# A change to a kernel

A Trainium2 kernel in raw Bass. Each change is traced through the code before it is run; then its result is given, and at the end why.

## The inputs

From the reference program:

~~~python
kernel_name = 'mk_conv_preact_d2_conv_nchw256_r2_c597e8'
~~~

The reference program's inputs, by name, type and shape:

~~~text
x: float32 [4, 128, 112, 112]
L0_conv_ln_gamma: float32 [128]
L0_conv_ln_beta: float32 [128]
L0_conv_w_qkv: float32 [384, 128]
L0_conv_b_qkv: float32 [384]
L0_conv_w_out: float32 [128, 128]
L0_conv_b_out: float32 [128]
L1_conv_Wqkv: float32 [128, 384]
L1_conv_bqkv: float32 [384]
L1_conv_dw_w: float32 [128, 1, 3, 3]
L1_conv_dw_b: float32 [128]
L1_conv_Wproj: float32 [128, 128]
L1_conv_bproj: float32 [128]
L1_conv_bn1_g: float32 [128]
L1_conv_bn1_b: float32 [128]
L1_conv_bn1_m: float32 [128]
L1_conv_bn1_v: float32 [128]
L1_conv_alpha1: float32 [1]
L1_conv_Wfc1: float32 [128, 1024]
L1_conv_bfc1: float32 [1024]
L1_conv_Wfc2: float32 [1024, 128]
L1_conv_bfc2: float32 [128]
L1_conv_bn2_g: float32 [128]
L1_conv_bn2_b: float32 [128]
L1_conv_bn2_m: float32 [128]
L1_conv_bn2_v: float32 [128]
L1_conv_alpha2: float32 [1]
~~~

## The kernel

This version passes the check below. Parts that the changes do not touch are left out, as marked.

~~~python
from contextlib import ExitStack
import numpy as np
import concourse.bass as bass
# ... lines 4 to 9 stand in the diff
P = 128
NIMG, C, H, W = 4, 128, 112, 112
HW = H * W
WIN, NH, HD = 8, 8, 16
STRIP_ROWS = WIN
STRIPS = H // STRIP_ROWS
STRIP = STRIP_ROWS * W
GROUP_PAIRS = (4, 3)
GROUP_FIRST = (0, 4)
GROUPS = 2 * STRIPS
QUADS = 4
VCOLS = 2 * (HD + 1)
BLOCK_ROWS = 4
BLOCK = BLOCK_ROWS * W
# ... lines 24 to 30 stand in the diff
GN_EPS, LN_EPS, BN_EPS = 1e-5, 1e-5, 1e-5
VEC = ["gamma", "beta", "bq", "bk", "bout", "dwb", "bproj", "g1", "b1", "m1", "v1", "a1", "bfc2",
       "g2", "b2", "m2", "v2", "a2", "mask_lo", "mask_hi", "bv", "blq"]
NVEC = len(VEC)
WMATS = ["wq", "wk", "wv", "wout", "lwq", "lwk", "lwv", "wproj"]
CMATS = ["ident", "gmat", "cmask", "bias_lk", "bias_lv"]
def build(nc, x_d, vec_d, fc1b_d, dw_d, wm_d, cm_d, w1_d, w2_d, sel_d, out_d):
    with ExitStack() as ctx:
        def sb(name, shape, dt=F32, stack=ctx):
            return stack.enter_context(nc.sbuf_tensor(name, shape, dt))
        def sem(name):
            return ctx.enter_context(nc.semaphore(name))
        ximg = sb("ximg", [P, HW])
        vec = sb("vec", [P, NVEC])
        fc1b = sb("fc1b", [P, NF])
# ... lines 46 to 55 stand in the diff
        par = sb("par", [P, 16])
        gstats = sb("gstats", [P, GROUPS, 6])
# ... lines 58 to 60 left out
        gcoef = sb("gcoef", [P, 4])
        ctxt = sb("ctxt", [P, P])
# ... lines 63 to 65 left out
        def v(name, n=1):
            k = VEC.index(name)
            return vec[:, k:k + n]
        def wmat(name):
            return wm[:, WMATS.index(name), :]
        def cmat(name):
            return cm[:, CMATS.index(name), :]
        PAR = ["bq_s", "bk_lo", "bk_hi", "s1", "B1", "cb", "s2", "B2", "r1", "r2"]
        def par_(name):
            k = PAR.index(name)
            return par[:, k:k + 1]
# ... lines 77 to 89 left out
        rden = sb("rden", [P, 2, 4, 8], F32, stack_b)
        oh = sb("oh", [P, 2, 512], F32, stack_b)
# ... lines 92 to 113 stand in the diff
        par_sq = sem("par_sq")
        par_chain = sem("par_chain")
        par_ready = sem("par_ready")
        cb_mm = sem("cb_mm")
        gst_ready = sem("gst_ready")
# ... lines 119 to 152 left out
        ot_ready = sem("ot_ready")
        out_mm = sem("out_mm")
# ... lines 155 to 176 stand in the diff
        y_ready = sem("y_ready")
        y_stored = [sem(f"y_stored{n}") for n in range(2)]
        NCONST = 8
        def windows(s, gg):
            w0, n = 2 * GROUP_FIRST[gg], 2 * GROUP_PAIRS[gg]
            a = ximg[:, bass.ds(s * STRIP, STRIP)]
# ... lines 183 to 186 left out
        def group_loop(eng, i, step, prologue, epilogue):
            prologue(i * GROUPS)
            def strip(s, g0):
                for gg in range(2):
                    def near(k, g=g0 + gg if g0 is not None else None):
                        return g is None or 0 <= g + k < GROUPS
                    step(i * GROUPS + s * 2 + gg, s, gg, near)
            strip(0, 0)
            with eng.Fori(1, STRIPS - 1) as s:
                strip(s, None)
# ... lines 197 to 238 stand in the diff
            for bb in range(2):
                sp.wait_ge(y_stored[bb], 16 * NIMG * STRIPS)
        @block.gpsimd
        def _(pool):
            g = nc.gpsimd
            g.memset(neghalf[:], -0.5).then_inc(ones_set, 1)
# ... lines 245 to 251 stand in the diff
            def gn_coef(n):
                pool.wait_ge(gvar_ready, n + 1)
                hold(pool)
                g.tensor_tensor(gcoef[:, 0:1], gdev[:, 1:2], neghalf[:, 0:1], ALU.pow).then_inc(grs_ready, 1)
                pool.wait_ge(grs_ready, n + 1)
                hold(pool)
# ... lines 258 to 270 left out
            def residual(G, s, gg):
# ... lines 272 to 274 left out
                g.tensor_tensor(xw, xw, by_window(ob[:, gg, :], gg), ALU.add).then_inc(x1_ready, 1)
            def step(G, s, gg, near):
                if near(-2):
                    residual(G - 2, s - 1, gg)
                if near(2):
                    ln_rstd(G + 2, gg)
            def epilogue(G0):
                for gg in range(2):
                    residual(G0 + GROUPS - 2 + gg, STRIPS - 1, gg)
# ... lines 284 to 300 stand in the diff
                act.wait_ge(xnt_mm, G + 1)
                a.activation(xn[:, gg, 0:n], bank[5][:, 0:n], ACT.Identity, bias=v("beta"),
                             scale=v("gamma")).then_inc(xn_ready, 1)
            def qk_evac(G, gg):
                n = P * GROUP_PAIRS[gg]
                act.wait_ge(q_mm, G + 1)
                for j in range(QUADS):
                    r = slice(32 * j, 32 * j + 32)
                    m = a.activation(qbd[r, gg, 0:n // 64, j, :],
                                     bank[4][r, 0:n].rearrange("p (w q) -> p w q", q=64), ACT.Identity,
                                     bias=par_("bq_s")[r], scale=float(HD) ** -0.5)
# ... lines 312 to 314 left out
                a.activation(kx[:, gg, 0:n // 64, 0, :], kp, ACT.Identity, bias=par_("bk_lo"),
                             scale=v("mask_lo"))
                a.activation(kx[:, gg, 0:n // 64, 1, :], kp, ACT.Identity, bias=par_("bk_hi"),
                             scale=v("mask_hi")).then_inc(k_ready, 1)
# ... lines 319 to 325 left out
            def ot_evac(G, gg):
                n = P * GROUP_PAIRS[gg]
                act.wait_ge(ot_mm, G + 1)
                a.activation(ot[:, gg, 0:n], bank[4][:, 0:n], ACT.Identity, bias=v("bv")).then_inc(ot_ready, 1)
# ... lines 330 to 338 left out
            def step(G, s, gg, near):
                if near(-2):
                    act.wait_ge(lnrs_ready, G + 1)
                    ob_evac(G - 2, gg)
                if near(1):
                    qk_evac(G + 1, 1 - gg)
                exps(G, gg)
                if near(2):
                    xn_evac(G + 2, gg)
                if near(-1):
                    ot_evac(G - 1, 1 - gg)
            def epilogue(G0):
                act.wait_ge(x1_ready, G0 + GROUPS - 2)
                ob_evac(G0 + GROUPS - 2, 0)
                ot_evac(G0 + GROUPS - 1, 1)
# ... lines 354 to 397 stand in the diff
            d.tensor_tensor(par_("bk_lo"), v("bk"), v("mask_lo"), ALU.mult)
# ... lines 399 to 405 stand in the diff
                    d.memset(vx[64 * s:64 * s + 64, b, :, :, c:c + 1], 1.0)
            dve.wait_ge(par_chain, 2)
            d.tensor_tensor(par_("r1"), par_("r1"), v("g1"), ALU.mult)
            d.tensor_tensor(par_("r2"), par_("r2"), v("g2"), ALU.mult).then_inc(par_chain, 1)
            dve.wait_ge(par_chain, 3)
            d.tensor_tensor(par_("B1"), v("m1"), par_("r1"), ALU.mult)
            d.tensor_tensor(par_("B2"), v("m2"), par_("r2"), ALU.mult)
            d.tensor_tensor(par_("s1"), par_("r1"), v("a1"), ALU.add)
            d.tensor_tensor(par_("s2"), par_("r2"), v("a2"), ALU.add).then_inc(par_chain, 1)
            dve.wait_ge(par_chain, 4)
            d.tensor_tensor(par_("B1"), v("b1"), par_("B1"), ALU.subtract)
# ... lines 417 to 422 stand in the diff
                hold(dve)
                d.bn_aggr(mv[:], gstats[:]).then_inc(gmv_ready, 1)
# ... lines 425 to 427 left out
                d.tensor_tensor(gdev[:, 0:1], mv[:, 0:1], gmv[:, 0:1], ALU.subtract).then_inc(gdev1, 1)
                dve.wait_ge(gdev1, n * 2 + 2)
                d.tensor_tensor(gdev[:, 0:1], gdev[:, 0:1], gdev[:, 0:1], ALU.mult).then_inc(gdev_ready, 1)
                dve.wait_ge(gvar_mm, n + 1)
                d.scalar_tensor_tensor(gdev[:, 1:2], bank[7][:, 2:3], GN_EPS, gmv[:, 1:2], ALU.add,
                                       ALU.add).then_inc(gvar_ready, 1)
            def gn_apply(G, s, gg):
                d.tensor_scalar(by_window(xg[:, gg, :], gg), windows(s, gg), gcoef[:, 0:1],
                                gcoef[:, 1:2], ALU.mult, ALU.add).then_inc(xg_ready, 1)
# ... lines 437 to 454 left out
            def v_evac(G, gg):
                n = GROUP_PAIRS[gg]
                dve.wait_ge(v_mm, G + 1)
                for w2 in range(2):
                    for s in range(2):
                        src = bank[4][64 * w2:64 * w2 + 64, 0:P * n]\
                            .rearrange("p (t j s d) -> p t j s d", j=QUADS, s=2, d=HD)[:, :, :, s, :]
                        dst = vx[64 * s:64 * s + 64, gg, w2:2 * n:2, :, (HD + 1) * s:(HD + 1) * s + HD]
# ... lines 463 to 479 left out
            def normalise(G, gg, h):
# ... lines 481 to 483 left out
                d.reciprocal(rden[:, gg, 2 * h:2 * h + k, :], src[:, :, :, HD]).then_inc(rden_ready, 1)
                dve.wait_ge(rden_ready, G * 2 + 1 + h)
                r = rden[:, gg, 2 * h:2 * h + k, :].unsqueeze(3).to_broadcast([P, k, 8, HD])
                dst = oh[:, gg, 2 * P * h:2 * P * h + P * k].rearrange("p (t e c) -> p t e c", e=8, c=HD)
                d.tensor_tensor(dst, src[:, :, :, 0:HD], r, ALU.mult).then_inc(oh_ready, 1)
# ... lines 489 to 497 left out
            def strip_stats(s, G):
                dve.wait_ge(x1_ready, G)
                for h in range(2):
                    src = ximg[:, bass.ds(s * STRIP + h * BLOCK, BLOCK)]
                    m = d.bn_stats(gstats[:, bass.ds(s * 2 + h, 1), :].rearrange("p a c -> p (a c)"), src)
                return m
            def step(G, s, gg, near):
                if near(2):
                    gn_apply(G + 2, s + 1, gg)
                maxima(G, gg)
                if near(-1):
                    normalise(G - 1, 1 - gg, 0)
                mt_evac(G, gg)
                if near(-1):
                    normalise(G - 1, 1 - gg, 1)
                if near(2):
                    ln_stats(G + 2, gg)
                if near(1):
                    cast_qk(G + 1, 1 - gg)
                if near(2):
                    ln_norm(G + 2, gg)
                if near(1):
                    v_evac(G + 1, 1 - gg)
                if gg == 1 and near(-2):
                    strip_stats(s - 1, G - 1)
            def epilogue(G0):
# ... lines 524 to 536 stand in the diff
                group_loop(dve, i, step, prologue, epilogue)
# ... lines 538 to 597 stand in the diff
            tr = nc.tensor.transpose
# ... lines 599 to 604 stand in the diff
                pe.wait_ge(gdev_ready, n + 1)
                mm(bank[7][:, 2:3], cmat("gmat"), gdev[:, 0:1], start=True, stop=True).then_inc(gvar_mm, 1)
            def ln_transpose(G, gg):
                pe.wait_ge(xg_ready, G + 1)
                for t in range(GROUP_PAIRS[gg]):
                    m = tr(bank[5][:, P * t:P * t + P], xg[:, gg, P * t:P * t + P], cmat("ident"))
# ... lines 611 to 616 left out
            def project_q(G, gg):
                n = P * GROUP_PAIRS[gg]
                pe.wait_ge(xn_ready, G + 1)
                mm(bank[4][:, 0:n], wmat("wq"), xn[:, gg, 0:n], start=True, stop=True).then_inc(q_mm, 1)
            def project_k(G, gg):
                n = P * GROUP_PAIRS[gg]
                mm(bank[5][:, 0:n], wmat("wk"), xn[:, gg, 0:n], start=True, stop=True).then_inc(k_mm, 1)
# ... lines 624 to 663 left out
            def out_project(G, gg):
                n = P * GROUP_PAIRS[gg]
                pe.wait_ge(ot_ready, G + 1)
                mm(bank[5][:, 0:n], wmat("wout"), ot[:, gg, 0:n], start=True, stop=True).then_inc(out_mm, 1)
# ... lines 668 to 676 left out
            def step(G, s, gg, near):
                ng = 1 - gg
                if near(-1):
                    pe.wait_ge(prob_ready, G)
                score_rows(G, gg)
                if near(1):
                    pe.wait_ge(xn_ready, G + 2)
                if near(-2):
                    out_project(G - 2, gg)
                if near(1):
                    if not near(-2):
                        pe.wait_ge(v_ready, G + 1)
                    project_q(G + 1, ng)
                    if near(-2):
                        pe.wait_ge(ob_ready, G - 1)
                    project_k(G + 1, ng)
                if near(-1):
                    pe.wait_ge(prob_ready, G)
                    pe.wait_ge(v_ready, G)
                    if near(-2):
                        pe.wait_ge(oh_ready, G * 2 - 2)
                    attend(G - 1, ng, 0)
                if near(1):
                    pe.wait_ge(q_ready, G + 2)
                else:
                    pe.wait_ge(ot_ready, G - 1)
                transpose_maxima(G, gg)
                if near(-1):
                    attend(G - 1, ng, 1)
                if near(2):
                    pe.wait_ge(k_ready, G + 2)
                    ln_transpose(G + 2, gg)
                pe.wait_ge(mt_ready, G + 1)
                score_cols(G, gg, 0)
                if near(1):
                    project_v(G + 1, ng)
                score_cols(G, gg, 1)
                if near(2):
                    ln_back(G + 2, gg)
                if near(-1):
                    if near(1):
                        pe.wait_ge(v_ready, G + 2)
                    out_transpose(G - 1, ng)
# ... lines 720 to 728 left out
            with pe.Fori(0, NIMG) as i:
                group_norm(i * 2)
# ... lines 731 to 813 stand in the diff
    eye = np.eye(P, dtype=np.float32)
# ... lines 815 to 817 left out
    cmask = (head[:, None] == head[None, :]).astype(np.float32) * np.float32(HD ** -0.5)
# ... lines 819 to 823 left out
def kernel(**inputs):
# ... lines 825 to 827 left out
    eye, gmat, cmask, sel, mask_lo, mask_hi = _constants()
# ... lines 829 to 870 left out
~~~

## The check

Each version is built for the chip and then run in the instruction-level simulator with its race detector on. The run must end, and the outputs must be finite and agree with the reference within bounds. A version can fail by a data race, a semaphore race, a deadlock, NaN or inf, wrong values, a read of memory that it has not written, or a refusal by the build. The simulator fills memory that was never written with NaN and refuses most reads of bytes that still belong to an earlier tile. The race detector takes semaphore waits and drains, with what follows from them, as order. Queue order serves between TensorE's matmuls and transposes, except in the row-tile case below; on another engine it does not order a compute instruction's write after an earlier compute instruction's read, whatever the distance. It also counts as data races, when nothing orders them, two engines on one PSUM bank and 32-partition quadrant, reads included; two matmuls from different row tiles of one tiling mode into one bank and quadrant; and two Pool instructions in which different Q7 cores both read or both write the same 16 partitions, the cores being counted from each operand's start partition. A wait on an engine's compute instruction covers its earlier compute instructions. Most reads of SBUF or PSUM bytes last written under another tensor's name are refused, padding included.

## Change 1, to the kernel above

~~~diff
--- before.py
+++ after.py
@@ -4,6 +4,7 @@
 from concourse import mybir
 F32 = mybir.dt.float32
 BF16 = mybir.dt.bfloat16
+F32R = mybir.dt.float32r
 ALU = mybir.AluOpType
 ACT = mybir.ActivationFunctionType
 AX = mybir.AxisListType
@@ -24,7 +25,12 @@
 BLOCKS = H // BLOCK_ROWS
 CM = 1024
 NF = CM // P
+QUADS_D = BLOCKS // 4
+Q_AT = 3
+FC2_LAG = 4
+CTX_LAG = 2
 QW = W + 2
+RING = 4 * BLOCK_ROWS + 2
 KV_TILES = STRIP // P
 KV_CHUNKS = ((0, 2), (2, 2), (4, 2), (6, 1))
 TAPS = [(dy, dx) for dy in range(3) for dx in range(3)]
@@ -46,10 +52,12 @@
         dw = sb("dw", [P, 9])
         wm = sb("wm", [P, len(WMATS), P])
         cm = sb("cm", [P, len(CMATS), P])
-        w1 = sb("w1", [P, CM])
-        w2 = sb("w2", [P, NF, P])
+        w1s = [sb(f"w1_{n}", [P, CM], F32R) for n in ("hi", "lo")]
+        w2s = [sb(f"w2_{n}", [P, NF, P], F32R) for n in ("hi", "lo")]
+        lws = [sb(f"lw_{n}", [P, 3, P], F32R) for n in ("hi", "lo")]
+        mtaps = [sb(f"mtap_{n}", [P, 9, P], F32R) for n in ("hi", "lo")]
+        qring = [sb(f"qring_{n}", [P, RING, QW], F32R) for n in ("hi", "lo")]
         wp9 = sb("wp9", [P, 9, P])
-        mtap = sb("mtap", [P, 9, P])
         ident16 = sb("ident16", [P, P], BF16)
         sel16 = sb("sel16", [32, 16, P], BF16)
         neghalf = sb("neghalf", [P, 4])
@@ -92,22 +100,35 @@
         ot = sb("ot", [P, 2, 512], F32, stack_b)
         ob = sb("ob", [P, 2, 512], F32, stack_b)
         stack_b.close()
-        stack_c = ctx.enter_context(ExitStack())
-        qimg = sb("qimg", [P, (H + 2) * QW], F32, stack_c)
-        tst = sb("tst", [P, 2, STRIP], F32, stack_c)
-        kv = sb("kv", [P, 2, 2, 2, P], F32, stack_c)
-        krel = sb("krel", [P, 2, 2, P], F32, stack_c)
-        tb = sb("tb", [P, BLOCK], F32, stack_c)
-        zb = sb("zb", [P, BLOCK], F32, stack_c)
-        t1 = sb("t1", [P, 2, BLOCK], F32, stack_c)
-        hb = sb("hb", [P, NF, BLOCK], F32, stack_c)
-        sel_f = hb[0:32, :, :].rearrange("p a b -> p (a b)")[:, 0:16 * P]
-        z2 = sb("z2", [P, BLOCK], F32, stack_c)
-        z3 = sb("z3", [P, BLOCK], F32, stack_c)
-        yb = sb("yb", [P, 2, BLOCK], F32, stack_c)
+        stack_c = ExitStack()
+        tfull = sb("tfull", [P, 2, STRIP], F32, stack_c)
+        tsth = sb("tsth", [P, 2, STRIP], F32R, stack_c)
+        tstl = sb("tstl", [P, 2, STRIP], F32R, stack_c)
+        kv = sb("kv", [P, 4, 2, 2, P], F32, stack_c)
+        krel = sb("krel", [P, 4, 2, P], F32, stack_c)
+        stack_c.close()
+        stack_s = ExitStack()
+        w1f = sb("w1f", [P, CM], F32, stack_s)
+        w2f = sb("w2f", [P, NF, P], F32, stack_s)
+        sel_f = sb("sel_f", [32, 16 * P], F32, stack_s)
+        stack_s.close()
+        tf = sb("tf", [P, 4, BLOCK])
+        tbh = sb("tbh", [P, 2, BLOCK], F32R)
+        tbl = sb("tbl", [P, 2, BLOCK], F32R)
+        qf = sb("qf", [P, BLOCK])
+        zb = sb("zb", [P, BLOCK])
+        t1 = sb("t1", [P, 2, BLOCK])
+        t1h = sb("t1h", [P, BLOCK], F32R)
+        t1l = sb("t1l", [P, BLOCK], F32R)
+        hf = sb("hf", [P, 2, BLOCK])
+        hh = sb("hh", [P, NF, BLOCK], F32R)
+        hl = sb("hl", [P, NF, BLOCK], F32R)
+        z2 = sb("z2", [P, BLOCK])
+        z3 = sb("z3", [P, BLOCK])
+        yb = sb("yb", [P, 2, BLOCK])
         bank = [ctx.enter_context(nc.psum_tensor(f"bank{n}", [P, 512], F32)) for n in range(8)]
         consts_loaded = sem("consts_loaded")
-        x_loaded = sem("x_loaded")
+        x_loaded = [sem(f"x_loaded{n}") for n in range(2)]
         ones_set = sem("ones_set")
         waits_passed = sem("waits_passed")
         consts_cast = sem("consts_cast")
@@ -155,22 +176,34 @@
         ob_ready = sem("ob_ready")
         x1_ready = sem("x1_ready")
         pad_ready = sem("pad_ready")
-        tst_ready = sem("tst_ready")
+        tfull_ready = sem("tfull_ready")
+        tsth_ready = sem("tsth_ready")
+        tstl_ready = sem("tstl_ready")
+        tf_ready = sem("tf_ready")
+        tbh_ready = sem("tbh_ready")
+        tbl_ready = sem("tbl_ready")
         lq_mm = sem("lq_mm")
-        lq_ready = sem("lq_ready")
+        qh_ready = sem("qh_ready")
+        ql_ready = sem("ql_ready")
+        weights_hi = sem("weights_hi")
+        weights_lo = sem("weights_lo")
         kv_mm = sem("kv_mm")
         kv_ready = sem("kv_ready")
         krel_ready = sem("krel_ready")
         ctx_mm = sem("ctx_mm")
         ctxt_ready = sem("ctxt_ready")
         mtap_mm = sem("mtap_mm")
-        mtap_ready = sem("mtap_ready")
-        tb_ready = sem("tb_ready")
+        mtaph_ready = sem("mtaph_ready")
+        mtapl_ready = sem("mtapl_ready")
         conv_mm = sem("conv_mm")
         zb_ready = sem("zb_ready")
         t1_ready = sem("t1_ready")
+        t1h_ready = sem("t1h_ready")
+        t1s_ready = sem("t1s_ready")
         h_mm = sem("h_mm")
-        h_ready = sem("h_ready")
+        hf_ready = sem("hf_ready")
+        hh_ready = sem("hh_ready")
+        hl_ready = sem("hl_ready")
         ff_mm = sem("ff_mm")
         z2_ready = sem("z2_ready")
         t2_ready = sem("t2_ready")
@@ -197,42 +230,55 @@
             strip(STRIPS - 1, GROUPS - 2)
             epilogue(i * GROUPS)
         def block_loop(eng, i, step):
-            def strip(s):
-                for bb in range(2):
-                    step(i * BLOCKS + s * 2 + bb, s, s * 2 + bb, bb,
-                         isinstance(s, int) and s == STRIPS - 1 and bb == 1)
-            strip(0)
-            with eng.Fori(1, STRIPS - 1) as s:
-                strip(s)
-            strip(STRIPS - 1)
+            def four(h, b0):
+                for u in range(4):
+                    def near(k, b=b0 + u if b0 is not None else None):
+                        return b is None or 0 <= b + k < BLOCKS
+                    step(i * BLOCKS + h * 4 + u, h * 2 + u // 2, h * 4 + u, u, near)
+            four(0, 0)
+            with eng.Fori(1, QUADS_D - 1) as h:
+                four(h, None)
+            four(QUADS_D - 1, BLOCKS - 4)
+        def ring_rows(u):
+            return slice(1 + BLOCK_ROWS * u, 1 + BLOCK_ROWS * (u + 1))
+        def ring_copies(u, prev, after):
+            return ([(RING - 1, 0)] if u == 0 and prev else []) + \
+                   ([(0, BLOCK_ROWS - 1)] if u == 3 and after else [])
         def hold(eng):
             eng.sem_inc(waits_passed, 1)
         block = ctx.enter_context(nc.Block())
         @block.sync
         def _(sp):
             for dst, src in ((vec, vec_d), (fc1b, fc1b_d), (dw, dw_d), (wm, wm_d), (cm, cm_d),
-                             (w1, w1_d), (w2, w2_d), (sel_f, sel_d)):
-                sp.dma_start(dst[:] if dst is not sel_f else sel_f, src).then_inc(consts_loaded, 16)
+                             (w1f, w1_d), (w2f, w2_d), (sel_f, sel_d)):
+                sp.dma_start(dst[:], src).then_inc(consts_loaded, 16)
             for s in range(STRIPS):
+                if s >= 2:
+                    sp.wait_ge(x_loaded[s % 2], 16 * (s // 2))
                 sp.dma_start(ximg[:, s * STRIP:(s + 1) * STRIP],
-                             x_d[0, :, s * STRIP:(s + 1) * STRIP]).then_inc(x_loaded, 16)
+                             x_d[0, :, s * STRIP:(s + 1) * STRIP]).then_inc(x_loaded[s % 2], 16)
             def store(i, b, bb, B):
                 sp.wait_ge(y_ready, B + 1)
                 sp.dma_start(out_d[bass.ds(i, 1), :, bass.ds(b * BLOCK, BLOCK)].rearrange("a p n -> p (a n)"),
                              yb[:, bb, :]).then_inc(y_stored[bb], 16)
             with sp.Fori(0, NIMG - 1) as i:
-                def strip(s, last):
+                def strip(h, sp_, last):
+                    s = h * 2 + sp_
                     for bb in range(2):
                         store(i, s * 2 + bb, bb, i * BLOCKS + s * 2 + bb)
+                    sp.wait_ge(x_loaded[sp_], (i * (STRIPS // 2) + (STRIPS // 2) + h) * 16)
+                    hold(sp)
                     if last:
                         for bb in range(2):
                             sp.wait_ge(y_stored[bb], (i + 1) * (16 * STRIPS))
                     sp.dma_start(ximg[:, bass.ds(s * STRIP, STRIP)],
                                  x_d[bass.ds(i + 1, 1), :, bass.ds(s * STRIP, STRIP)]
-                                 .rearrange("a p n -> p (a n)")).then_inc(x_loaded, 16)
-                with sp.Fori(0, STRIPS - 1) as s:
-                    strip(s, False)
-                strip(STRIPS - 1, True)
+                                 .rearrange("a p n -> p (a n)")).then_inc(x_loaded[sp_], 16)
+                with sp.Fori(0, STRIPS // 2 - 1) as h:
+                    strip(h, 0, False)
+                    strip(h, 1, False)
+                strip(STRIPS // 2 - 1, 0, False)
+                strip(STRIPS // 2 - 1, 1, True)
             with sp.Fori(0, STRIPS) as s:
                 for bb in range(2):
                     store(NIMG - 1, s * 2 + bb, bb, (NIMG - 1) * BLOCKS + s * 2 + bb)
@@ -245,7 +291,9 @@
             g.memset(vx[:], 0.0).then_inc(ones_set, 1)
             g.memset(mx[:], 0.0).then_inc(ones_set, 1)
             g.memset(qbd[:], 0.0).then_inc(ones_set, 1)
-            pool.wait_ge(ones_set, 4)
+            for q in qring:
+                g.memset(q[:].bitcast(F32), 0.0).then_inc(ones_set, 1)
+            pool.wait_ge(ones_set, 6)
             pool.wait_ge(par_sq, 2)
             g.tensor_tensor(par_("r1"), par_("s1"), neghalf[:, 0:1], ALU.pow).then_inc(par_chain, 1)
             g.tensor_tensor(par_("r2"), par_("s2"), neghalf[:, 0:1], ALU.pow).then_inc(par_chain, 1)
@@ -284,17 +332,26 @@
             with pool.Fori(0, NIMG) as i:
                 gn_coef(i * 2)
                 group_loop(pool, i, step, prologue, epilogue)
-                pool.wait_ge(x1_ready, (i + 1) * GROUPS)
-                hold(pool)
-                qv = qimg[:].rearrange("p (r c) -> p r c", c=QW)
-                g.memset(qv[:, 0:1, :], 0.0)
-                g.memset(qv[:, H + 1:H + 2, :], 0.0)
-                g.memset(qv[:, 1:H + 1, 0:1], 0.0)
-                g.memset(qv[:, 1:H + 1, QW - 1:QW], 0.0).then_inc(pad_ready, 1)
                 gn_coef(i * 2 + 1)
+                with pool.Fori(0, STRIPS // 2) as h:
+                    for sp in range(2):
+                        pool.wait_ge(tsth_ready, i * STRIPS + h * 2 + sp + 1)
+                        g.tensor_tensor(tstl[:, sp, :], tfull[:, sp, :], tsth[:, sp, :].bitcast(F32),
+                                        ALU.subtract).then_inc(tstl_ready, 1)
+                for row, b in ((RING - 1, BLOCKS - 5), (0, BLOCKS - 4)):
+                    pool.wait_ge(conv_mm, i * BLOCKS + b + 1)
+                    hold(pool)
+                    for q in qring:
+                        m = g.memset(q[:, row, :].bitcast(F32), 0.0)
+                    m.then_inc(pad_ready, 1)
         @block.scalar
         def _(act):
             a = nc.scalar
+            act.wait_ge(consts_loaded, 16 * NCONST)
+            a.activation(w1s[0][:], w1f[:], ACT.Copy)
+            a.activation(w2s[0][:], w2f[:], ACT.Copy)
+            a.activation(lws[0][:], wm[:, WMATS.index("lwq"):WMATS.index("lwq") + 3, :], ACT.Copy)\
+                .then_inc(weights_hi, 1)
             act.wait_ge(par_ready, 1)
             def xn_evac(G, gg):
                 n = P * GROUP_PAIRS[gg]
@@ -354,44 +411,77 @@
                 ob_evac(G0 + GROUPS - 1, 1)
             with act.Fori(0, NIMG) as i:
                 group_loop(act, i, step, prologue, epilogue)
-                act.wait_ge(pad_ready, i + 1)
-                def krel_evac(K, cc, n):
-                    act.wait_ge(kv_ready, K + 1)
-                    a.activation(krel[:, cc % 2, 0:n, :], kv[:, cc % 2, 0:n, 0, :], ACT.Relu)\
-                        .then_inc(krel_ready, 1)
-                def strip_c(s, first):
-                    for bb in range(2):
-                        B = i * BLOCKS + s * 2 + bb
-                        act.wait_ge(lq_mm, B + 1)
-                        rows = qimg[:, bass.ds((s * 2 + bb) * (BLOCK_ROWS * QW) + QW, BLOCK_ROWS * QW)]
-                        a.activation(rows.rearrange("p (r c) -> p r c", c=QW)[:, :, 1:W + 1],
-                                     bank[4 + bb][:, 0:BLOCK].rearrange("p (r c) -> p r c", c=W),
-                                     ACT.Relu, bias=v("blq")).then_inc(lq_ready, 1)
+                def high_strip(s, sp):
+                    act.wait_ge(tfull_ready, i * STRIPS + s + 1)
+                    a.activation(tsth[:, sp, :], tfull[:, sp, :], ACT.Copy).then_inc(tsth_ready, 1)
+                def strip_c(s):
                     for cc, (_, n) in enumerate(KV_CHUNKS):
                         K = (i * STRIPS + s) * len(KV_CHUNKS) + cc
-                        if not (first and cc < 2):
-                            act.wait_ge(ctx_mm, K - 1)
-                        krel_evac(K, cc, n)
-                strip_c(0, True)
-                with act.Fori(1, STRIPS) as s:
-                    strip_c(s, False)
+                        act.wait_ge(kv_ready, K + 1)
+                        a.activation(krel[:, cc, 0:n, :], kv[:, cc, 0:n, 0, :], ACT.Relu)\
+                            .then_inc(krel_ready, 1)
+                high_strip(0, 0)
+                with act.Fori(0, STRIPS // 2 - 1) as h:
+                    high_strip(h * 2 + 1, 1)
+                    strip_c(h * 2)
+                    high_strip(h * 2 + 2, 0)
+                    strip_c(h * 2 + 1)
+                high_strip(STRIPS - 1, 1)
+                strip_c(STRIPS - 2)
+                strip_c(STRIPS - 1)
+                def tb_high(B, u):
+                    act.wait_ge(tf_ready, B + 1)
+                    a.activation(tbh[:, u % 2, :], tf[:, u, :], ACT.Copy).then_inc(tbh_ready, 1)
+                def q_high(B, u, prev=True, after=True):
+                    act.wait_ge(lq_mm, B + 1)
+                    if prev:
+                        act.wait_ge(ql_ready, B)
+                    a.activation(qf[:], bank[5][:, 0:BLOCK], ACT.Relu, bias=v("blq"))
+                    rows = bank[5][:, 0:BLOCK].rearrange("p (r c) -> p r c", c=W)
+                    for ring, row in ring_copies(u, prev, after):
+                        a.activation(qring[0][:, ring, 1:W + 1], rows[:, row, :], ACT.Relu, bias=v("blq"))
+                    a.activation(qring[0][:, ring_rows(u), 1:W + 1], rows, ACT.Relu, bias=v("blq"))\
+                        .then_inc(qh_ready, 1)
+                def hidden(B, j):
+                    H = B * NF + j
+                    act.wait_ge(h_mm, H + 1)
+                    if j >= 2:
+                        act.wait_ge(hl_ready, H - 1)
+                    a.activation(hf[:, j % 2, :], bank[j % 4][:, 0:BLOCK], ACT.Gelu,
+                                 bias=fc1b[:, j:j + 1]).then_inc(hf_ready, 1)
+                    act.wait_ge(hf_ready, H + 1)
+                    a.activation(hh[:, j, :], hf[:, j % 2, :], ACT.Copy).then_inc(hh_ready, 1)
+                def t1_high(B):
+                    act.wait_ge(zb_ready, B + 1)
+                    a.activation(t1h[:], zb[:], ACT.Identity, bias=par_("B1"), scale=par_("s1"))\
+                        .then_inc(t1h_ready, 1)
+                def step_d(B, s, b, u, near):
+                    if near(2):
+                        tb_high(B + 2, (u + 2) % 4)
+                    for j in range(NF):
+                        hidden(B, j)
+                        if j == Q_AT and near(2):
+                            q_high(B + 2, (u + 2) % 4, after=near(3))
+                    if near(1):
+                        t1_high(B + 1)
+                B0 = i * BLOCKS
+                tb_high(B0, 0)
+                tb_high(B0 + 1, 1)
+                q_high(B0, 0, prev=False)
                 act.wait_ge(mtap_mm, i + 1)
                 for t in range(3):
-                    m = a.activation(mtap[:, 3 * t:3 * t + 3, :],
+                    m = a.activation(mtaps[0][:, 3 * t:3 * t + 3, :],
                                      bank[t][:, 0:3 * P].rearrange("p (t o) -> p t o", o=P), ACT.Copy)
-                m.then_inc(mtap_ready, 1)
-                def step_d(B, s, b, bb, last):
-                    for j in range(NF):
-                        act.wait_ge(h_mm, B * NF + j + 1)
-                        a.activation(hb[:, j, :], bank[j % 4][:, 0:BLOCK], ACT.Gelu,
-                                     bias=fc1b[:, j:j + 1]).then_inc(h_ready, 1)
+                m.then_inc(mtaph_ready, 1)
+                q_high(B0 + 1, 1)
+                t1_high(B0)
                 block_loop(act, i, step_d)
         @block.vector
         def _(dve):
             d = nc.vector
             dve.wait_ge(consts_loaded, 16 * NCONST)
             d.tensor_copy(ident16[:], cmat("ident"))
-            d.tensor_copy(sel16[:].rearrange("p a b -> p (a b)"), sel_f).then_inc(consts_cast, 1)
+            d.tensor_copy(sel16[:].rearrange("p a b -> p (a b)"), sel_f[:]).then_inc(consts_cast, 1)
             for t in range(9):
                 d.tensor_scalar(wp9[:, t, :], wmat("wproj"), dw[:, t:t + 1], None, ALU.mult)
             d.tensor_scalar(par_("bq_s"), v("bq"), float(HD) ** -0.5, None, ALU.mult)
@@ -399,7 +489,7 @@
             d.tensor_tensor(par_("bk_hi"), v("bk"), v("mask_hi"), ALU.mult)
             d.tensor_scalar(par_("s1"), v("v1"), BN_EPS, None, ALU.add).then_inc(par_sq, 1)
             d.tensor_scalar(par_("s2"), v("v2"), BN_EPS, None, ALU.add).then_inc(par_sq, 1)
-            dve.wait_ge(ones_set, 4)
+            dve.wait_ge(ones_set, 6)
             for s in range(2):
                 c = (HD + 1) * s + HD
                 for b in range(2):
@@ -417,6 +507,11 @@
             d.tensor_tensor(par_("B2"), v("b2"), par_("B2"), ALU.subtract)
             dve.wait_ge(cb_mm, 1)
             d.tensor_tensor(par_("cb"), bank[7][:, 0:1], v("bproj"), ALU.add).then_inc(par_ready, 1)
+            dve.wait_ge(weights_hi, 1)
+            d.tensor_tensor(w1s[1][:], w1f[:], w1s[0][:].bitcast(F32), ALU.subtract)
+            d.tensor_tensor(w2s[1][:], w2f[:], w2s[0][:].bitcast(F32), ALU.subtract)
+            d.tensor_tensor(lws[1][:], wm[:, WMATS.index("lwq"):WMATS.index("lwq") + 3, :],
+                            lws[0][:].bitcast(F32), ALU.subtract).then_inc(weights_lo, 1)
             dve.wait_ge(par_ready, 1)
             def group_norm(n):
                 dve.wait_ge(gst_ready, n + 1)
@@ -524,13 +619,16 @@
                 normalise(G0 + GROUPS - 1, 1, 0)
                 normalise(G0 + GROUPS - 1, 1, 1)
                 strip_stats(STRIPS - 1, G0 + GROUPS).then_inc(gst_ready, 1)
-            with dve.Fori(0, NIMG) as i:
-                dve.wait_ge(x_loaded, (i + 1) * (16 * STRIPS))
-                hold(dve)
-                with dve.Fori(0, GROUPS) as h:
-                    d.bn_stats(gstats[:, bass.ds(h, 1), :].rearrange("p a c -> p (a c)"),
-                               ximg[:, bass.ds(h * BLOCK, BLOCK)])
-                d.engine_nop().then_inc(gst_ready, 1)
+            def loaded_stats(s):
+                for h in range(2):
+                    src = ximg[:, bass.ds(s * STRIP + h * BLOCK, BLOCK)]
+                    m = d.bn_stats(gstats[:, bass.ds(s * 2 + h, 1), :].rearrange("p a c -> p (a c)"), src)
+                return m
+            for s in range(STRIPS):
+                dve.wait_ge(x_loaded[s % 2], 16 * (s // 2 + 1))
+                m = loaded_stats(s)
+            m.then_inc(gst_ready, 1)
+            def image(i, next_image):
                 group_norm(i * 2)
                 dve.wait_ge(gcoef_ready, i * 2 + 1)
                 hold(dve)
@@ -538,60 +636,113 @@
                 group_norm(i * 2 + 1)
                 dve.wait_ge(gcoef_ready, i * 2 + 2)
                 hold(dve)
-                def norm_strip(s, sp):
-                    d.tensor_scalar(tst[:, sp, :], ximg[:, bass.ds(s * STRIP, STRIP)], gcoef[:, 0:1],
-                                    gcoef[:, 1:2], ALU.mult, ALU.add).then_inc(tst_ready, 1)
-                def strip_c(s, first):
+                def norm_strip(s, sp, reuse=True):
+                    if reuse:
+                        dve.wait_ge(tstl_ready, i * STRIPS + s - 1)
+                    d.tensor_scalar(tfull[:, sp, :], ximg[:, bass.ds(s * STRIP, STRIP)], gcoef[:, 0:1],
+                                    gcoef[:, 1:2], ALU.mult, ALU.add).then_inc(tfull_ready, 1)
+                def strip_c(s):
                     for cc, (_, n) in enumerate(KV_CHUNKS):
-                        K = (i * STRIPS + s) * len(KV_CHUNKS) + cc
-                        dve.wait_ge(kv_mm, K + 1)
-                        if not (first and cc < 2):
-                            dve.wait_ge(ctx_mm, K - 1)
-                        src = bank[2 + cc % 2][:, 0:2 * P * n].rearrange("p (t c) -> p t c", c=2 * P)
+                        dve.wait_ge(kv_mm, (i * STRIPS + s) * len(KV_CHUNKS) + cc + 1)
+                        src = bank[2 + cc][:, 0:2 * P * n].rearrange("p (t c) -> p t c", c=2 * P)
                         bias = cm[:, CMATS.index("bias_lk"):CMATS.index("bias_lk") + 2, :]\
                             .rearrange("p (a b) c -> p a (b c)", a=1).to_broadcast([P, n, 2 * P])
-                        d.tensor_tensor(kv[:, cc % 2, 0:n].rearrange("p t b c -> p t (b c)"), src, bias,
+                        d.tensor_tensor(kv[:, cc, 0:n].rearrange("p t b c -> p t (b c)"), src, bias,
                                         ALU.add).then_inc(kv_ready, 1)
-                norm_strip(0, 0)
-                norm_strip(1, 1)
-                strip_c(0, True)
-                norm_strip(2, 0)
-                strip_c(1, False)
-                with dve.Fori(1, STRIPS // 2 - 1) as h:
+                norm_strip(0, 0, False)
+                norm_strip(1, 1, False)
+                with dve.Fori(0, STRIPS // 2 - 1) as h:
                     for sp in range(2):
-                        norm_strip(h * 2 + sp + 1, 1 - sp)
-                        strip_c(h * 2 + sp, False)
-                norm_strip(STRIPS - 1, 1)
-                strip_c(STRIPS - 2, False)
-                strip_c(STRIPS - 1, False)
-                dve.wait_ge(ctx_mm, (i + 1) * (STRIPS * len(KV_CHUNKS)))
-                d.tensor_tensor(ctxt[:], bank[6][:, 0:P], cmat("cmask"), ALU.mult).then_inc(ctxt_ready, 1)
-                def mix(B, b, bb):
-                    d.tensor_scalar(tb[:], ximg[:, bass.ds(b * BLOCK, BLOCK)], gcoef[:, 0:1],
-                                    gcoef[:, 1:2], ALU.mult, ALU.add).then_inc(tb_ready, 1)
-                    dve.wait_ge(tb_ready, B + 1)
+                        strip_c(h * 2 + sp)
+                        norm_strip(h * 2 + sp + 2, sp)
+                strip_c(STRIPS - 2)
+                strip_c(STRIPS - 1)
+                def norm_block(B, b, u):
+                    d.tensor_scalar(tf[:, u, :], ximg[:, bass.ds(b * BLOCK, BLOCK)], gcoef[:, 0:1],
+                                    gcoef[:, 1:2], ALU.mult, ALU.add).then_inc(tf_ready, 1)
+                def tb_low(B, u):
+                    dve.wait_ge(tbh_ready, B + 1)
+                    d.tensor_tensor(tbl[:, u % 2, :], tf[:, u, :], tbh[:, u % 2, :].bitcast(F32),
+                                    ALU.subtract).then_inc(tbl_ready, 1)
+                def q_low(B, u, prev=True, after=True):
+                    dve.wait_ge(qh_ready, B + 1)
+                    rows = qf[:].rearrange("p (r c) -> p r c", c=W)
+                    for ring, row in ring_copies(u, prev, after):
+                        d.tensor_tensor(qring[1][:, ring, 1:W + 1], rows[:, row, :],
+                                        qring[0][:, ring, 1:W + 1].bitcast(F32), ALU.subtract)
+                    d.tensor_tensor(qring[1][:, ring_rows(u), 1:W + 1], rows,
+                                    qring[0][:, ring_rows(u), 1:W + 1].bitcast(F32), ALU.subtract)\
+                        .then_inc(ql_ready, 1)
+                def h_low(B, j):
+                    dve.wait_ge(hh_ready, B * NF + j + 1)
+                    d.tensor_tensor(hl[:, j, :], hf[:, j % 2, :], hh[:, j, :].bitcast(F32),
+                                    ALU.subtract).then_inc(hl_ready, 1)
+                def mix(B, u):
                     dve.wait_ge(conv_mm, B + 1)
-                    d.scalar_tensor_tensor(zb[:], bank[4 + bb][:, 0:BLOCK], par_("cb"), tb[:], ALU.add,
+                    d.scalar_tensor_tensor(zb[:], bank[4][:, 0:BLOCK], par_("cb"), tf[:, u, :], ALU.add,
                                            ALU.add).then_inc(zb_ready, 1)
                     dve.wait_ge(zb_ready, B + 1)
-                    d.tensor_scalar(t1[:, bb, :], zb[:], par_("s1"), par_("B1"), ALU.mult, ALU.add)\
+                    d.tensor_scalar(t1[:, u % 2, :], zb[:], par_("s1"), par_("B1"), ALU.mult, ALU.add)\
                         .then_inc(t1_ready, 1)
-                def step_d(B, s, b, bb, last):
-                    if not last:
-                        mix(B + 1, b + 1, 1 - bb)
+                    dve.wait_ge(t1_ready, B + 1)
+                    dve.wait_ge(t1h_ready, B + 1)
+                    d.tensor_tensor(t1l[:], t1[:, u % 2, :], t1h[:].bitcast(F32), ALU.subtract)\
+                        .then_inc(t1s_ready, 1)
+                def finish(B, s, b, bb, near):
                     dve.wait_ge(ff_mm, B + 1)
                     d.scalar_tensor_tensor(z2[:], bank[6 + bb][:, 0:BLOCK], v("bfc2"), t1[:, bb, :],
                                            ALU.add, ALU.add).then_inc(z2_ready, 1)
                     dve.wait_ge(z2_ready, B + 1)
                     d.tensor_scalar(z3[:], z2[:], par_("s2"), par_("B2"), ALU.mult, ALU.add)\
                         .then_inc(t2_ready, 1)
-                    if not (isinstance(b, int) and b < 2):
+                    if near(-2):
                         dve.wait_ge(y_stored[bb], (i * STRIPS + s) * 16)
                     dve.wait_ge(t2_ready, B + 1)
                     d.tensor_tensor(yb[:, bb, :], z3[:], ximg[:, bass.ds(b * BLOCK, BLOCK)],
                                     ALU.add).then_inc(y_ready, 1)
-                mix(i * BLOCKS, 0, 0)
+                def next_stats(s, sp):
+                    dve.wait_ge(x_loaded[sp], (i + 1) * (16 * STRIPS // 2) + s * 8 + (16 - 8 * sp))
+                    hold(dve)
+                    return loaded_stats(s)
+                def step_d(B, s, b, u, near):
+                    if near(2):
+                        tb_low(B + 2, (u + 2) % 4)
+                    for j in range(NF):
+                        h_low(B, j)
+                        if j == Q_AT + 1 and near(2):
+                            q_low(B + 2, (u + 2) % 4, after=near(3))
+                    if near(3):
+                        norm_block(B + 3, b + 3, (u + 3) % 4)
+                    if next_image and u % 2 == 1 and near(-4):
+                        next_stats(s - 2, u // 2)
+                    if near(1):
+                        mix(B + 1, (u + 1) % 4)
+                    finish(B, s, b, u % 2, near)
+                B0 = i * BLOCKS
+                dve.wait_ge(tstl_ready, (i + 1) * STRIPS)
+                for b in range(2):
+                    norm_block(B0 + b, b, b)
+                tb_low(B0, 0)
+                dve.wait_ge(ctx_mm, (i + 1) * (STRIPS * len(KV_CHUNKS)))
+                d.tensor_tensor(ctxt[:], bank[6][:, 0:P], cmat("cmask"), ALU.mult).then_inc(ctxt_ready, 1)
+                tb_low(B0 + 1, 1)
+                norm_block(B0 + 2, 2, 2)
+                q_low(B0, 0, prev=False)
+                dve.wait_ge(mtaph_ready, i + 1)
+                for t in range(3):
+                    m = d.tensor_tensor(mtaps[1][:, 3 * t:3 * t + 3, :],
+                                        bank[t][:, 0:3 * P].rearrange("p (t o) -> p t o", o=P),
+                                        mtaps[0][:, 3 * t:3 * t + 3, :].bitcast(F32), ALU.subtract)
+                m.then_inc(mtapl_ready, 1)
+                q_low(B0 + 1, 1)
+                mix(B0, 0)
                 block_loop(dve, i, step_d)
+                if next_image:
+                    next_stats(STRIPS - 2, 0)
+                    next_stats(STRIPS - 1, 1).then_inc(gst_ready, 1)
+            with dve.Fori(0, NIMG - 1) as i:
+                image(i, True)
+            image(NIMG - 1, False)
         @block.tensor
         def _(pe):
             mm = nc.tensor.matmul
@@ -599,6 +750,7 @@
             pe.wait_ge(consts_loaded, 16 * NCONST)
             pe.wait_ge(consts_cast, 1)
             mm(bank[7][:, 0:1], wmat("wproj"), v("dwb"), start=True, stop=True).then_inc(cb_mm, 1)
+            pe.wait_ge(weights_lo, 1)
             def group_norm(n):
                 pe.wait_ge(gmv_ready, n + 1)
                 mm(bank[7][:, 0:2], cmat("gmat"), mv[:], start=True, stop=True).then_inc(gmean_mm, 1)
@@ -731,83 +883,99 @@
                 group_loop(pe, i, step, prologue, epilogue)
                 group_norm(i * 2 + 1)
                 pe.wait_ge(ob_ready, (i + 1) * GROUPS)
-                def lq(s, sp, bb):
-                    B = i * BLOCKS + s * 2 + bb
-                    mm(bank[4 + bb][:, 0:BLOCK], wmat("lwq"), tst[:, sp, bb * BLOCK:(bb + 1) * BLOCK],
-                       start=True, stop=True).then_inc(lq_mm, 1)
-                def lkv(sp, cc):
+                def lkv(s, sp, cc):
                     t0, n = KV_CHUNKS[cc]
                     for t in range(n):
-                        m = mm(bank[2 + cc % 2][:, 2 * P * t:2 * P * t + 2 * P],
-                               tst[:, sp, P * (t0 + t):P * (t0 + t) + P],
-                               wm[:, WMATS.index("lwk"):WMATS.index("lwk") + 2, :].rearrange("p a b -> p (a b)"),
-                               start=True, stop=True)
+                        c = slice(P * (t0 + t), P * (t0 + t) + P)
+                        for k, (x, w) in enumerate(((tsth, lws[0]), (tsth, lws[1]), (tstl, lws[0]))):
+                            if cc == 0 and t == 0 and k == 2:
+                                pe.wait_ge(tstl_ready, i * STRIPS + s + 1)
+                            m = mm(bank[2 + cc][:, 2 * P * t:2 * P * t + 2 * P], x[:, sp, c],
+                                   w[:, 1:3, :].rearrange("p a b -> p (a b)"), start=(k == 0), stop=(k == 2))
                     m.then_inc(kv_mm, 1)
                 def context(K, cc, first=False, last=False):
                     n = KV_CHUNKS[cc][1]
                     pe.wait_ge(krel_ready, K + 1)
                     for t in range(n):
-                        m = mm(bank[6][:, 0:P], kv[:, cc % 2, t, 1, :], krel[:, cc % 2, t, :],
+                        m = mm(bank[6][:, 0:P], kv[:, cc, t, 1, :], krel[:, cc, t, :],
                                start=(first and t == 0), stop=(last and t == n - 1), skip_group_check=True)
                     m.then_inc(ctx_mm, 1)
+                NK = len(KV_CHUNKS)
                 def strip_c(s, sp, first):
-                    K0 = (i * STRIPS + s) * len(KV_CHUNKS)
-                    pe.wait_ge(tst_ready, i * STRIPS + s + 1)
-                    for bb in range(2):
-                        if not first:
-                            pe.wait_ge(lq_ready, i * BLOCKS + s * 2 + bb - 1)
-                        lq(s, sp, bb)
-                    for cc in range(len(KV_CHUNKS)):
-                        if cc >= 2:
-                            pe.wait_ge(kv_ready, K0 + cc - 1)
-                        elif not first:
-                            pe.wait_ge(kv_ready, K0 + cc - 1)
-                        lkv(sp, cc)
-                        if cc > 0:
-                            context(K0 + cc - 1, cc - 1, first=(first and cc == 1))
-                        elif not first:
-                            context(K0 - 1, len(KV_CHUNKS) - 1)
+                    pe.wait_ge(tsth_ready, i * STRIPS + s + 1)
+                    for cc in range(NK):
+                        lkv(s, sp, cc)
+                        if cc >= CTX_LAG or not first:
+                            context((i * STRIPS + s) * NK + cc - CTX_LAG, (cc - CTX_LAG) % NK,
+                                    first=(first and cc == CTX_LAG))
                 strip_c(0, 0, True)
                 strip_c(1, 1, False)
                 with pe.Fori(1, STRIPS // 2) as h:
                     for sp in range(2):
                         strip_c(h * 2 + sp, sp, False)
-                context((i + 1) * (STRIPS * len(KV_CHUNKS)) - 1, len(KV_CHUNKS) - 1, last=True)
+                for cc in range(NK - CTX_LAG, NK):
+                    context((i + 1) * (STRIPS * NK) - NK + cc, cc, last=(cc == NK - 1))
+                def split_mm(out, w, x, start=True, stop=True):
+                    mm(out, w[0], x[0], start=start, stop=False)
+                    mm(out, w[1], x[0], start=False, stop=False)
+                    return mm(out, w[0], x[1], start=False, stop=stop)
+                def lq(B, u):
+                    pe.wait_ge(tbh_ready, B + 1)
+                    pe.wait_ge(tbl_ready, B + 1)
+                    split_mm(bank[5][:, 0:BLOCK], [w[:, 0, :] for w in lws],
+                             [tbh[:, u % 2, :], tbl[:, u % 2, :]]).then_inc(lq_mm, 1)
+                def conv(B, u, near):
+                    pe.wait_ge(ql_ready, B + 2 if near(1) else B + 1)
+                    if not near(1):
+                        pe.wait_ge(pad_ready, (i + 1) * 2)
+                    for t, (dy, dx) in enumerate(TAPS):
+                        src = [q[:, BLOCK_ROWS * u + dy:BLOCK_ROWS * (u + 1) + dy, dx:dx + W] for q in qring]
+                        m = split_mm(bank[4][:, 0:BLOCK], [mt[:, t, :] for mt in mtaps], src,
+                                     start=(t == 0), stop=(t == 8))
+                    m.then_inc(conv_mm, 1)
+                def fc1(B, j):
+                    if j >= 4:
+                        pe.wait_ge(hf_ready, B * NF + j - 3)
+                    out = bank[j % 4][:, 0:BLOCK]
+                    w = [x[:, P * j:P * j + P] for x in w1s]
+                    if j == 0:
+                        pe.wait_ge(t1h_ready, B + 1)
+                    mm(out, w[0], t1h[:], start=True, stop=False)
+                    mm(out, w[1], t1h[:], start=False, stop=False)
+                    if j == 0:
+                        pe.wait_ge(t1s_ready, B + 1)
+                    mm(out, w[0], t1l[:], start=False, stop=True).then_inc(h_mm, 1)
+                def fc2(B, u, j):
+                    out = bank[6 + u % 2][:, 0:BLOCK]
+                    pe.wait_ge(hh_ready, B * NF + j + 1)
+                    mm(out, w2s[0][:, j, :], hh[:, j, :], start=(j == 0), stop=False)
+                    mm(out, w2s[1][:, j, :], hh[:, j, :], start=False, stop=False)
+                    pe.wait_ge(hl_ready, B * NF + j + 1)
+                    m = mm(out, w2s[0][:, j, :], hl[:, j, :], start=False, stop=(j == NF - 1))
+                    if j == NF - 1:
+                        m.then_inc(ff_mm, 1)
+                def step_d(B, s, b, u, near):
+                    for j in range(NF):
+                        fc1(B, j)
+                        if j >= FC2_LAG:
+                            fc2(B, u, j - FC2_LAG)
+                        if j == Q_AT and near(2):
+                            lq(B + 2, (u + 2) % 4)
+                    if near(1):
+                        conv(B + 1, (u + 1) % 4, lambda k: near(k + 1))
+                    for j in range(NF - FC2_LAG, NF):
+                        fc2(B, u, j)
+                B0 = i * BLOCKS
+                lq(B0, 0)
                 pe.wait_ge(ctxt_ready, i + 1)
                 for t in range(3):
                     m = mm(bank[t][:, 0:3 * P], ctxt[:], wp9[:, 3 * t:3 * t + 3, :].rearrange("p a b -> p (a b)"),
                            start=True, stop=True)
                 m.then_inc(mtap_mm, 1)
-                pe.wait_ge(lq_ready, (i + 1) * BLOCKS)
-                pe.wait_ge(mtap_ready, i + 1)
-                def conv(B, b, bb):
-                    for t, (dy, dx) in enumerate(TAPS):
-                        src = qimg[:, bass.ds(b * (BLOCK_ROWS * QW) + dy * QW, BLOCK_ROWS * QW)]\
-                            .rearrange("p (r c) -> p r c", c=QW)[:, :, dx:dx + W]
-                        m = mm(bank[4 + bb][:, 0:BLOCK], mtap[:, t, :], src, start=(t == 0), stop=(t == 8))
-                    m.then_inc(conv_mm, 1)
-                def fc1(B, bb, j):
-                    pe.wait_ge(h_ready, B * NF + j - 3) if j >= 4 else None
-                    mm(bank[j % 4][:, 0:BLOCK], w1[:, P * j:P * j + P], t1[:, bb, :], start=True,
-                       stop=True).then_inc(h_mm, 1)
-                def fc2(B, bb, j):
-                    pe.wait_ge(h_ready, B * NF + j + 1)
-                    m = mm(bank[6 + bb][:, 0:BLOCK], w2[:, j, :], hb[:, j, :], start=(j == 0),
-                           stop=(j == NF - 1))
-                    if j == NF - 1:
-                        m.then_inc(ff_mm, 1)
-                LAG = 3
-                def step_d(B, s, b, bb, last):
-                    pe.wait_ge(t1_ready, B + 1)
-                    for j in range(NF):
-                        fc1(B, bb, j)
-                        if j >= LAG:
-                            fc2(B, bb, j - LAG)
-                    if not last:
-                        conv(B + 1, b + 1, 1 - bb)
-                    for j in range(NF - LAG, NF):
-                        fc2(B, bb, j)
-                conv(i * BLOCKS, 0, 0)
+                pe.wait_ge(qh_ready, B0 + 1)
+                lq(B0 + 1, 1)
+                pe.wait_ge(mtapl_ready, i + 1)
+                conv(B0, 0, lambda k: True)
                 block_loop(pe, i, step_d)
 _HEAD_ORDER = np.concatenate([np.arange(HD) + HD * (j + 4 * s) for j in range(QUADS) for s in range(2)])
 def _constants():
~~~

### Trace

1. Hunks in order.
- Constants: F32R, QUADS_D=28/4=7, Q_AT=3, FC2_LAG=4, CTX_LAG=2, RING=18.
- SBUF: weights, taps and the q ring become hi/lo F32R pairs. `qimg` gives way to `qring`. `stack_c` and `stack_s` are now closed, and the block tensors lie at the same base.
- Semaphores: `x_loaded` becomes two, plus many hi/lo handshakes.
- `block_loop` is unrolled by four; SP loads by parity; Pool sets ring padding and computes `tstl`.
- ACT makes high parts, DVE low parts. PE runs three products; kv uses banks 2–5, lq bank 5, conv bank 4, fc1 banks 0–3, fc2 banks 6/7.

2. Startup. `w1f`, `w2f` and `sel_f` share bytes with phase tensors. Could `xg` overwrite them early? ACT reads, then `weights_hi`; DVE subtracts, then `weights_lo`; PE does `pe.wait_ge(weights_lo, 1)` before any `group_norm`. Phase writes follow `gcoef_ready`, hence that wait. PE issues `cb_mm` before its new wait, and from PE and ACT DVE needs only `cb_mm` and `weights_hi`, so there is no cycle. `ones_set` counts four older memsets plus two rings: 6.

3. Space. Persistent tensors grow by 45088−12800=32288 bytes; the old `stack_c` took 93968, the block tensors take 64512. That top rises 2832. `stack_b`'s size is partly left out, so its total cannot be formed.

4. Overlay of `stack_c` by block tensors. `tfull` 0–7168 lies under `tf`; `tsth` to 14336 under `tbh`, `tbl`; `tstl` to 21504 under `qf`, `zb`, `t1`; `kv`, `krel` to 33792 under `t1h`, `t1l`, `hf` and the start of `hh`. `norm_block` follows `dve.wait_ge(tstl_ready, (i + 1) * STRIPS)`, so ACT and Pool have finished `tfull`. `tbh` follows `tf_ready`, after DVE waited for all `kv_mm`. Does `t1h` hit `kv` while context reads it? `t1_high` waits `zb_ready`, which needs `conv_mm`, after the contexts in TensorE's queue. Ordered.

5. `yb` at 60928–64512 may now lie under phase-B tensors. Could a store still be reading it? SP's last strip waits both `y_stored` at (i+1)*224 before its load; `next_stats(STRIPS - 1, 1)` waits for that load and raises `gst_ready`, which gates the next image's phase B. That closes it.

6. Loads. Each parity gets 7 loads an image. SP waits (7i+7+h)*16 before load h on its semaphore, so only one is in flight; the Trainium skill warns that two DMAs sharing a semaphore can fill each other's count. DVE's value for s=2h or 2h+1 is 112(i+1)+16h+16, exact for both. At u odd, b=2s+1, DVE waits for strip s−2, whose stores need `finish(B-4)`: already issued. Strips 0–11 are covered in the loop, 12 and 13 after. An overwritten ximg strip was last read by `finish`, under `y_ready`.

7. Phase C, strip s, chunk cc, K=4s+cc. Does `lkv` overwrite bank 2+cc before DVE reads K−4? The preceding context is K−3 and waits `krel_ready` K−2, implying `kv_ready` K−2; K−4 needs only K−3. For s=1, cc=0, context 1 waits krel 2. DVE's overwrite of `kv[cc]` waits `kv_mm` K+1, behind context K−4 on PE. `norm_strip(2)` waits `tstl_ready` 1 and follows `strip_c(0)`, so PE has finished `tsth` slot 0. Within a bank, the t=0 group ends before t=1's `start` clears bits, so sharing the bank is harmless.

8. Context tail: in strip 1, cc=0 gives K=2, buffer 2; after the loop, chunks 2 and 3. All 56 per image are issued once, the first at cc==2 of strip 0.

9. Block preamble. PE: lq(0), taps after `ctxt_ready`, lq(1) after `qh_ready` 1, then `mtapl_ready`, conv. ACT: tb 0, 1, q 0, tap high, q 1, t1 high. DVE: norm 0, 1, tb_low 0, ctxt, tb_low 1, norm 2, q_low 0, tap low, q_low 1, mix. Each wait is met by something earlier. Banks 0–2 are read by ACT and then DVE across `mtaph_ready`, so no bank collision.

10. Steady step B.
- Bank 5: lq(B+2) waits `tbh_ready` B+3; tb_high(B+2) is behind q_high(B+1) on ACT.
- Bank 4: conv(B+1) follows fc1(B)'s `t1s_ready` B+1, after mix(B) read it.
- Banks 0–3: j=0 waits `t1h_ready`, behind hidden(B−1,7); j>=4 waits hf count 8B+j−3, exactly j−4's.
- Banks 6/7: `t1s_ready` for B follows `finish(B-2)` on DVE.

11. Is `hf` overwritten at j=0, 1, which lack an `hl_ready` wait? hidden(B,0) waits `h_mm`, whose last product follows `t1s_ready` from mix(B), itself after h_low(B−1,7). Safe. For j=2 the wait H−1 is the count of h_low H−2. `hh` and `hl` reuse follows `h_mm`, behind all fc2(B−1). `t1h` reuse waits zb of B+1, hence conv(B+1), behind all fc1(B). `zb` reuse: mix(B) waited `t1h_ready` and `t1_ready`. `tf` slot of B−1 is free after mix(B−1).

12. Ring. Block u uses rows 4u+1..4u+4 and reads 4u..4u+5. q_high(B+2) overwrites B−2's rows, last read by conv(B−1); `lq_mm` B+3 is behind conv(B). For u=0, row 17 gets its first row; for u=3, row 0 gets its last. `qf` reuse waits `ql_ready`.

13. Image edges. Memset of row 17 waits conv_mm 28i+24 (block 23), which itself waited `ql_ready` for block 24, so the copies landed. Row 0 waits for block 24, the last reader; block 27 has `after=near(3)` false and does not rewrite it. conv(27) waits `pad_ready` 2(i+1). Image 0 has the initial zeros and the untouched side columns.

14. Does a step stall? conv(27): near(2) false, so `ql_ready` 28 and `pad_ready`. PE lq needs tb_low at the head of DVE's step; conv needs q_low after h_low 4; DVE mix needs conv; finish needs fc2, which needs only h_low 7. No cycle.

15. Numerics and legality. hi·hi + lo·hi + hi·lo keeps all but the lo·lo term. `t1h` from ACT may differ from DVE's rounding, but `t1l = t1 − t1h` absorbs it. Both matmul operands are F32R; ring memsets pass a F32 bitcast, and the Trainium skill does not say whether the build demands F32R producers there. Pool touches SBUF only.

16. Weighing: no fault followed from the printed lines. The riskiest new access is ACT's ring overwrite beside conv, closed by `act.wait_ge(lq_mm, B + 1)`. Residual doubt: the F32R build rules and `stack_b`'s size. A pass is forecast.

Verdict before the run: it passes the check (chance of passing: 80 in 100).

### Result

The version passed the check.

## Why change 1 passed

A near version deadlocked:

~~~text
DeadlockException: Deadlock detected!
simulate(): machine quiescent with 13 timeline(s) still parked — deadlock:
  Core 0: DVE waits for PE, PE waits for DVE.
  The program has branches, so an instruction said to be still to come may never run.
  Core 0: DVE is stuck at I-1626 (TensorTensor, kernel.py:509): cb_mm (Sem109) is 0 and must be >= 1. PE I-4098 (Matmult, kernel.py:753) would add 1, but PE is stuck at it.
  Core 0: PE is stuck at I-4098 (Matmult, kernel.py:753): weights_lo (Sem160) is 0 and must be >= 1. DVE I-1630 (TensorTensor, kernel.py:513) would add 1, but comes 3 instructions after I-1626, where DVE is stuck.
[cut]
~~~

From that version to this one:

~~~diff
--- before.py
+++ after.py
@@ -750,6 +750,6 @@
             pe.wait_ge(consts_loaded, 16 * NCONST)
             pe.wait_ge(consts_cast, 1)
+            mm(bank[7][:, 0:1], wmat("wproj"), v("dwb"), start=True, stop=True).then_inc(cb_mm, 1)
             pe.wait_ge(weights_lo, 1)
-            mm(bank[7][:, 0:1], wmat("wproj"), v("dwb"), start=True, stop=True).then_inc(cb_mm, 1)
             def group_norm(n):
                 pe.wait_ge(gmv_ready, n + 1)
~~~

The easiest place to break is start-up, where two new handshakes meet an old one. DVE stops at `dve.wait_ge(cb_mm, 1)` before it forms `par_("cb")`. Only after that does it take `weights_hi`, write the three low parts and raise `weights_lo`. PE must therefore issue the `cb_mm` matmul before `pe.wait_ge(weights_lo, 1)`, and this version does. The matmul's operands are `wmat("wproj")` and `v("dwb")`, loaded under `consts_loaded`; it needs no split weight. ACT's `weights_hi` depends only on `consts_loaded`, so no cycle remains.

The near version swaps just those two PE lines. The message then shows the cycle. DVE is stuck at I-1626 with `cb_mm` at 0. PE I-4098, which would raise it, is stuck because `weights_lo` is 0. DVE I-1630, which would raise that, comes 3 instructions after I-1626.

The deciding rule comes from the code and the message: an engine's stream does not pass an unmet wait, so an increment behind the wait cannot feed a wait that it indirectly serves. As far as the printed lines show, the later reuse of banks, ring rows and overlaid bytes is ordered by waits. A chip run of either version was not run.

The trace in hindsight. The forecast was right. Step 2 decided it: it set PE's `cb_mm` matmul ahead of the new wait, noted what DVE needs, and found no cycle. That is exactly the order the near version reverses. The weighing named the ring overwrite as the riskiest access; its closing line holds, but the near run shows start-up as the breaking point.

Recounting gives 45088, 12800, 93968, 64512 and 2832 bytes, loads at 112(i+1)+16h+16, and 56 contexts an image. 

Step 3 left the `stack_b` total open, and step 15 left open whether the build demands F32R producers for the ring memsets. The pass settles both for this build and simulator. Step 2's use of `gcoef_ready` leans partly on left-out lines.

To carry over. When a change adds a semaphore wait near the head of an engine's stream, list the increments queued behind it. Check that the engine raising that semaphore waits for none of them first.
